# A change to a kernel

A Trainium2 kernel in raw Bass. Each change is traced through the code before it is run; then its result is given, and at the end why.

## The inputs

From the reference program:

~~~python
kernel_name = 'mk_sandwich_d1_jaxref_r8_0d0db9'
~~~

The reference program's inputs, by name, type and shape:

~~~text
L0_attn_x: float32 [4, 1024, 128]
L0_attn_segment_pos: int32 [8, 512]
L0_attn_a_param: float32 [128]
L0_attn_ig_w: float32 [8, 16, 16]
L0_attn_ig_b: float32 [8, 16]
L0_attn_ag_w: float32 [8, 16, 16]
L0_attn_ag_b: float32 [8, 16]
L0_ffn_gate_w: float32 [8, 128]
L0_ffn_expert_bias: float32 [8]
L0_ffn_w_up: float32 [8, 176, 128]
L0_ffn_w_down: float32 [8, 128, 176]
L0_ffn_shared_w_up: float32 [176, 128]
L0_ffn_shared_w_down: float32 [128, 176]
~~~

## The kernel

This version passes the check below.

~~~python
from contextlib import ExitStack
import concourse.bass as bass
from concourse import mybir
ALU = mybir.AluOpType
ACT = mybir.ActivationFunctionType
AX = mybir.AxisListType
F32 = mybir.dt.float32
BF16 = mybir.dt.bfloat16
I32 = mybir.dt.int32
P = 128
LN_EPS = 1e-5
MULT_FLOOR = 1e-7
PREFIX_FLOOR = 1e-7
LN_PREFIX_FLOOR = -16.11809565095832
RGLRU_C = 8.0
RSQRT_BITS = float(0x5F3759DF)
NEWTON_STEPS = 3
NEWTON_OPS = 3 * NEWTON_STEPS + 3
def sandwich_kernel(nc, x, a_param, ig_w, ig_b, ag_w, ag_b, gate_w, expert_bias,
                    w_up, w_down, shared_up, shared_down, out):
    B, T, D = x.shape
    H, BW, _ = ig_w.shape
    E, HID, _ = w_up.shape
    TOK = B * T
    NT = TOK // P
    GT = 4
    GW = GT * P
    NG = TOK // GW
    GPB = NG // B
    HT = E * HID // P
    SH = HID // 2
    NUP = HT + 2
    assert D == P and E * HID % P == 0 and NG == B * GPB and T == GPB * GW
    DOWN = []
    for j in range(HT):
        for e in range(E):
            lo, hi = max(0, e * HID - j * P), min(P, (e + 1) * HID - j * P)
            if lo < hi:
                DOWN.append((j, e, lo, hi))
    NBLK = len(DOWN)
    n_masked = sum((lo > 0) + (hi < P) for _, _, lo, hi in DOWN)
    UP_ORDER = [0, 1, 2, 3, HT, 4, 5, 6, HT + 1, *range(7, HT)]
    CHUNKS = [(0, 4), (4, 8), (8, 11), (11, NUP)]
    POOL_SQ = (1, 3, 4, 6, 7, 8, 9)
    POOL_SQ_0 = (1, 3, 4, 6, 8)
    SHARED = [k for k in range(NUP) if UP_ORDER[k] >= HT]
    def pool_squares(g):
        return POOL_SQ if g else POOL_SQ_0
    def n_pool(g):
        return sum(len(pool_squares(e)) for e in range(g + 1))
    NROUTER = 17
    NLN = 5
    ROUTE = [(0, 5), (5, 8), (8, 11), (11, NROUTER)]
    def ups_of(g, i):
        return [(g + 1, k) for k in range(*CHUNKS[i]) if g + 1 < NG]
    x_dram = x.rearrange("b (c p) d -> p (b c) d", p=P)
    out_dram = out.rearrange("b (c p) d -> p (b c) d", p=P)
    with ExitStack() as ctx:
        def sb(name, shape, dt=F32):
            return ctx.enter_context(nc.sbuf_tensor(name, shape, dt))
        def ps(name, shape, dt=F32):
            return ctx.enter_context(nc.psum_tensor(name, shape, dt))
        def sem(name):
            return ctx.enter_context(nc.semaphore(name))
        psT = ps("psT", [P, GT, P])
        psF = ps("psF", [P, 512])
        psU = ps("psU", [P, 2, 512])
        psZ = ps("psZ", [P, 2, E, P])
        logits = psF[:, P:2 * P].rearrange("p (t e) -> p t e", t=GT)[:, :, 0:E]
        ident = sb("ident", [P, P])
        identb = sb("identb", [P, P], BF16)
        wgx = sb("wgx", [P, P])
        wga = sb("wga", [P, P])
        gate_nat = sb("gate_nat", [E, P])
        gateT = sb("gateT", [P, E])
        ebias = sb("ebias", [P, E])
        rank = sb("rank", [P, E])
        gw_nat = sb("gw_nat", [P, 2, BW])
        head = sb("head", [P, H])
        cols = sb("cols", [P, 16])
        wup_nat = sb("wup_nat", [P, HT, P])
        wdn_nat = sb("wdn_nat", [P, E * HID])
        sup_nat = sb("sup_nat", [SH, 2, P])
        sdn_nat = sb("sdn_nat", [P, HID])
        wupT = sb("wupT", [P, HT, P], BF16)
        rows = sb("rows", [P, NBLK])
        wdT = sb("wdT", [P, NBLK, P], BF16)
        supT = sb("supT", [P, 2, SH])
        sdnT = sb("sdnT", [SH, 2, P])
        x_tok = sb("x_tok", [P, NT, P])
        xn_tok = sb("xn_tok", [P, 2, GT, P])
        xn3_tok = sb("xn3_tok", [P, 2, GT, P])
        xT = sb("xT", [P, NG, GW])
        gx = sb("gx", [P, NG, GW])
        la = sb("la", [P, B, T])
        mu = sb("mu", [P, NG, GW])
        Ls = sb("Ls", [P, T])
        qs = sb("qs", [P, B, T])
        hT = sb("hT", [P, 2, GW])
        x3T = sb("x3T", [P, 2, GW])
        x3b = sb("x3b", [P, 2, GW], BF16)
        gb = sb("gb", [P, 2, HT, GW], BF16)
        hs = sb("hs", [SH, 2, 2, GW])
        zs = sb("zs", [P, 2, E, P], BF16)
        fs = sb("fs", [P, 2, GT, P])
        ob = sb("ob", [P, 2, GT, P])
        st = sb("st", [P, NT, 6])
        mv = sb("mv", [P, 4, NT, 2])
        lnv = sb("lnv", [P, 4, NT])
        rstd = sb("rstd", [P, 4, NT])
        nmr = sb("nmr", [P, 4, NT])
        vn = sb("vn", [P, 3, NT])
        yn = sb("yn", [P, 3, NT])
        rn = sb("rn", [P, 3, NT])
        kk = sb("kk", [P, NT])
        er = sb("er", [P, 2, GT, E])
        rt = sb("rt", [P, 12, GT, E])
        rm = sb("rm", [P, 4, GT])
        w2 = sb("w2", [P, NT, E])
        laf = la[:, :, :].rearrange("p b (g n) -> p (b g) n", n=GW)
        zeroc, epsc, onec, igb, agb, apar, sp4, sp8 = (cols[:, i:i + 1] for i in range(8))
        spt = cols[:, 8:13]
        s_x = [sem(f"s_xload{g}") for g in range(NG)]
        s_wg0 = sem("s_wg0")
        s_gates = sem("s_gates")
        s_wrt = sem("s_wrt")
        s_wup = sem("s_wup")
        s_wdn = sem("s_wdn")
        s_wsh = sem("s_wsh")
        s_id0 = sem("s_id0")
        s_id = sem("s_id")
        s_idb = sem("s_idb")
        s_const = sem("s_const")
        s_rank = sem("s_rank")
        s_sp = sem("s_sp")
        s_spd = sem("s_spd")
        s_wt = sem("s_wt")
        s_we = sem("s_we")
        s_rows = sem("s_rows")
        s_nw = [sem(f"s_nw{k}") for k in range(3)]
        s_lnm = sem("s_lnm")
        s_dv = sem("s_dv")
        s_rv = sem("s_rv")
        s_ln = sem("s_ln")
        s_st = [sem(f"s_st{k}") for k in range(4)]
        s_r = [sem(f"s_r{k}") for k in range(4)]
        s_nm = [sem(f"s_nm{k}") for k in range(4)]
        s_xn0 = sem("s_xn0")
        s_xn = sem("s_xn")
        s_xn3 = sem("s_xn3")
        s_xp = sem("s_xp")
        s_xT = sem("s_xT")
        s_z = sem("s_z")
        s_t = sem("s_t")
        s_ta = sem("s_ta")
        s_a2 = sem("s_a2")
        s_la = sem("s_la")
        s_u = sem("s_u")
        s_ym = sem("s_ym")
        s_m = sem("s_m")
        s_n = sem("s_n")
        s_L = sem("s_L")
        s_lq = sem("s_lq")
        s_q = sem("s_q")
        s_h = sem("s_h")
        s_hp = sem("s_hp")
        s_x2 = sem("s_x2")
        s_x3p = sem("s_x3p")
        s_x3 = sem("s_x3")
        s_x3b = sem("s_x3b")
        s_rt = sem("s_rlog")
        s_er = sem("s_er")
        s_w = sem("s_w")
        s_up = sem("s_up")
        s_relu = sem("s_relu")
        s_sqd = sem("s_sqd")
        s_sqp = sem("s_sqp")
        s_down = sem("s_down")
        s_zs = sem("s_zs")
        s_f = sem("s_f")
        s_fe = sem("s_fe")
        s_y = sem("s_y")
        s_yp = sem("s_yp")
        s_kk = sem("s_kk")
        s_wgb = sem("s_wgb")
        s_o2 = sem("s_o2")
        s_out = [sem(f"s_out{k}") for k in range(2)]
        block = ctx.enter_context(nc.Block())
        def hidden(g, j):
            return gb[:, g % 2, j, :] if j < HT else hs[:, g % 2, j - HT, :]
        def tiles(g):
            return slice(g * GT, (g + 1) * GT)
        PREP = [("small", 0, 5), ("up", 0, 4), ("up", 4, 8), ("up", 8, HT), ("down", 0, 4), ("down", 4, 8),
                ("down", 8, HT)]
        UPS_A, UPS_B, UPS_C = range(0, 4), range(4, 6), range(6, NUP)
        psW = psF[:, :].rearrange("p (t d) -> p t d", d=P)
        @block.sync
        def _(sp):
            for g in range(NG):
                sp.dma_start(x_tok[:, tiles(g), :], x_dram[:, tiles(g), :]).then_inc(s_x[g], 16)
            sp.dma_start(wup_nat[:, :, :], w_up.rearrange("e h d -> (e h) d").rearrange("(j p) d -> p j d", p=P)
                         ).then_inc(s_wup, 16)
            sp.dma_start(wdn_nat[:, :].rearrange("d (e h) -> d e h", e=E), w_down.rearrange("e d h -> d e h")
                         ).then_inc(s_wdn, 16)
            sp.dma_start(sup_nat[:, :, :], shared_up.rearrange("(c p) d -> p c d", p=SH)).then_inc(s_wsh, 16)
            sp.dma_start(sdn_nat[:, :], shared_down).then_inc(s_wsh, 16)
            sp.dma_start(gate_nat[:, :], gate_w).then_inc(s_wrt, 16)
            sp.dma_start(ebias[:, :], expert_bias.rearrange("(o e) -> o e", o=1).broadcast_to([P, E])
                         ).then_inc(s_wrt, 16)
            for g in range(NG):
                sp.wait_ge(s_o2, g + 1)
                sp.dma_start(out_dram[:, tiles(g), :], ob[:, g % 2, :, :]).then_inc(s_out[g % 2], 16)
            for k in range(2):
                sp.wait_ge(s_out[k], 16 * NG // 2)
        @block.gpsimd
        def _(pool):
            nc.gpsimd.memset(head[:, :], 1.0).then_inc(s_wg0, 1)
            nc.gpsimd.memset(ident[:, :], 0.0).then_inc(s_id0, 1)
            pool.wait_ge(s_id0, 1)
            nc.gpsimd.affine_select(out=ident[:, :], in_=ident[:, :], compare_op=ALU.not_equal, fill=1.0, base=0,
                                    pattern=[[-1, P]], channel_multiplier=1).then_inc(s_id, 1)
            pool.wait_ge(s_wg0, 1)
            nc.gpsimd.affine_select(out=head[:, :], in_=head[:, :], compare_op=ALU.is_ge, fill=0.0, base=0,
                                    pattern=[[-BW, H]], channel_multiplier=1).then_inc(s_wg0, 1)
            pool.wait_ge(s_wg0, 2)
            nc.gpsimd.affine_select(out=head[:, :], in_=head[:, :], compare_op=ALU.is_ge, fill=0.0, base=BW - 1,
                                    pattern=[[BW, H]], channel_multiplier=-1).then_inc(s_wg0, 1)
            for e in range(E):
                nc.gpsimd.memset(rank[:, e:e + 1], float(E - e)).then_inc(s_rank, 1)
            nc.gpsimd.memset(rows[:, :], 1.0).then_inc(s_rows, 1)
            for n, (j, e, lo, hi) in enumerate(DOWN):
                if lo > 0:
                    pool.wait_ge(s_rows, 1)
                    nc.gpsimd.affine_select(out=rows[:, n:n + 1], in_=rows[:, n:n + 1], compare_op=ALU.is_ge,
                                            fill=0.0, base=-lo, pattern=[[0, 1]], channel_multiplier=1
                                            ).then_inc(s_rows, 1)
                if hi < P:
                    pool.wait_ge(s_rows, 1)
                    nc.gpsimd.affine_select(out=rows[:, n:n + 1], in_=rows[:, n:n + 1], compare_op=ALU.is_ge,
                                            fill=0.0, base=hi - 1, pattern=[[0, 1]], channel_multiplier=-1
                                            ).then_inc(s_rows, 1)
            def normalise(k, g, dst, done):
                pool.wait_ge(s_nm[k], g + 1)
                for i in range(GT):
                    t = g * GT + i
                    last = nc.gpsimd.tensor_scalar(dst[:, g % 2, i, :], x_tok[:, t, :], rstd[:, k, t:t + 1],
                                                   nmr[:, k, t:t + 1], ALU.mult, ALU.add)
                last.then_inc(done, 1)
            def gate_input(g):
                pool.wait_ge(s_u, g + 1)
                pool.wait_ge(s_m, g + 1)
                nc.gpsimd.tensor_tensor(gx[:, g, :], gx[:, g, :], mu[:, g, :], ALU.mult).then_inc(s_n, 1)
            def log_ratio(b):
                pool.wait_ge(s_L, b + 1)
                nc.gpsimd.tensor_tensor(qs[:, b, 1:T], Ls[:, 1:T], Ls[:, 0:T - 1], ALU.subtract).then_inc(s_lq, 1)
            for g in range(1, NG):
                if g == NLN:
                    for gg in range(GPB):
                        gate_input(gg)
                if g >= 2:
                    pool.wait_ge(s_xp, g - 1)
                normalise(0, g, xn_tok, s_xn)
            def squares(g, lo, hi):
                for k in pool_squares(g):
                    if lo <= k < hi:
                        pool.wait_ge(s_relu, NUP * g + k + 1)
                        v = hidden(g, UP_ORDER[k])
                        nc.gpsimd.tensor_tensor(v, v, v, ALU.mult).then_inc(s_sqp, 1)
            log_ratio(1)
            gate_input(GPB)
            squares(0, 0, NUP)
            log_ratio(2)
            for g in range(NG + 1):
                for i in range(GT):
                    c, d = g + 2, g - 1
                    if i == 2 and c < NG:
                        if c >= 2:
                            pool.wait_ge(s_x3p, c - 1)
                        normalise(2, c, xn3_tok, s_xn3)
                    if (g, i) == (2, 0):
                        log_ratio(3)
                    if i == 1 and g + 3 < NG:
                        gate_input(g + 3)
                    for e, k in ups_of(g, i):
                        if k in pool_squares(e):
                            pool.wait_ge(s_relu, NUP * e + k + 1)
                            v = hidden(e, UP_ORDER[k])
                            nc.gpsimd.tensor_tensor(v, v, v, ALU.mult).then_inc(s_sqp, 1)
                    if i == 3 and d >= 0:
                        pool.wait_ge(s_kk, d + 1)
                        pool.wait_ge(s_fe, GT * (d + 1))
                        for ii in range(2, GT):
                            u = d * GT + ii
                            v = fs[:, d % 2, ii, :]
                            last = nc.gpsimd.tensor_scalar(v, v, rstd[:, 3, u:u + 1], kk[:, u:u + 1],
                                                           ALU.mult, ALU.add)
                        last.then_inc(s_yp, 1)
                        pool.wait_ge(s_yp, d + 1)
                        pool.wait_ge(s_y, d + 1)
                        if d >= 2:
                            pool.wait_ge(s_out[d % 2], 16 * (d // 2))
                        nc.gpsimd.tensor_tensor(ob[:, d % 2, :, :], fs[:, d % 2, :, :], x_tok[:, tiles(d), :],
                                                ALU.add).then_inc(s_o2, 1)
        @block.scalar
        def _(act):
            nc.scalar.preload_act_table_set("natural_log_exp_and_others")
            act.dma_start(gw_nat[:, 0, :], ig_w.rearrange("h i j -> (h i) j")).then_inc(s_gates, 16)
            act.dma_start(gw_nat[:, 1, :], ag_w.rearrange("h i j -> (h i) j")).then_inc(s_gates, 16)
            act.dma_start(apar, a_param.rearrange("(d o) -> d o", o=1)).then_inc(s_gates, 16)
            act.dma_start(igb, ig_b.rearrange("h (j o) -> (h j) o", o=1)).then_inc(s_gates, 16)
            act.dma_start(agb, ag_b.rearrange("h (j o) -> (h j) o", o=1)).then_inc(s_gates, 16)
            lncount = [0]
            def inv_std(k, g):
                act.wait_ge(s_st[k], g + 1)
                nc.scalar.activation(lnv[:, k, tiles(g)], mv[:, k, tiles(g), 1], ACT.Ln, bias=epsc).then_inc(s_ln, 1)
                lncount[0] += 1
                act.wait_ge(s_ln, lncount[0])
                nc.scalar.activation(rstd[:, k, tiles(g)], lnv[:, k, tiles(g)], ACT.Exp,
                                     scale=-0.5).then_inc(s_r[k], 1)
            def evacuate(n):
                kind, lo, hi = PREP[n]
                act.wait_ge(s_wt, n + 1)
                src = psW
                if kind == "up":
                    nc.scalar.copy(wupT[:, lo:hi, :], src[:, 0:hi - lo, :]).then_inc(s_we, 1)
                elif kind == "down":
                    act.wait_ge(s_rows, 1 + n_masked)
                    for m, (j, e, _, _) in enumerate(DOWN):
                        if lo <= j < hi:
                            last = nc.scalar.activation(wdT[:, m, :], src[:, j - lo, :], ACT.Identity,
                                                        bias=zeroc, scale=rows[:, m:m + 1])
                    last.then_inc(s_we, 1)
                else:
                    nc.scalar.copy(supT[:, :, :], src[:, 0:2, 0:SH])
                    nc.scalar.copy(sdnT[:, :, :], src[0:SH, 2:4, :])
                    nc.scalar.copy(gateT[:, :], src[:, 0, SH:SH + E]).then_inc(s_we, 1)
            def copy_xT(g):
                act.wait_ge(s_xp, g + 1)
                nc.scalar.copy(xT[:, g, :], psU[:, g % 2, :]).then_inc(s_xT, 1)
            act.wait_ge(s_const, 1)
            inv_std(0, 0)
            inv_std(0, 1)
            act.wait_ge(s_gates, 16 * 5)
            nc.scalar.activation(spt[:, 0:1], apar, ACT.Abs).then_inc(s_sp, 1)
            act.wait_ge(s_sp, 1)
            nc.scalar.activation(spt[:, 1:2], spt[:, 0:1], ACT.Exp, scale=-1.0).then_inc(s_sp, 1)
            act.wait_ge(s_sp, 2)
            nc.scalar.activation(spt[:, 3:4], spt[:, 1:2], ACT.Ln, bias=onec).then_inc(s_sp, 1)
            inv_std(0, 2)
            copy_xT(0)
            inv_std(0, 3)
            copy_xT(1)
            inv_std(0, 4)
            act.wait_ge(s_spd, 5)
            nc.scalar.preload_act_table_set("exp_and_others")
            def gates(g):
                if 2 <= g + 1 < NG:
                    copy_xT(g + 1)
                act.wait_ge(s_z, g + 1)
                zx = psZ[:, g % 2, 0:4, :].rearrange("p e d -> p (e d)")
                za = psZ[:, g % 2, 4:8, :].rearrange("p e d -> p (e d)")
                nc.scalar.activation(laf[:, g, :], za, ACT.Tanh, bias=agb, scale=0.5).then_inc(s_ta, 1)
                nc.scalar.activation(gx[:, g, :], zx, ACT.Tanh, bias=igb, scale=0.5).then_inc(s_t, 1)
                act.wait_ge(s_ta, g + 1)
                nc.scalar.activation(mu[:, g, :], laf[:, g, :], ACT.Exp, bias=sp8, scale=sp8).then_inc(s_a2, 1)
            def multiplier(g):
                act.wait_ge(s_ym, g + 1)
                nc.scalar.activation(mu[:, g, :], mu[:, g, :], ACT.Ln, scale=-0.25).then_inc(s_lnm, 1)
                act.wait_ge(s_lnm, g + 1 - GPB)
                nc.scalar.activation(mu[:, g, :], mu[:, g, :], ACT.Exp, scale=0.5).then_inc(s_m, 1)
            def ratio(b):
                act.wait_ge(s_lq, b + 1)
                nc.scalar.activation(qs[:, b, 1:T], qs[:, b, 1:T], ACT.Exp).then_inc(s_q, 1)
            def relu(g, k):
                n = NUP * g + k
                act.wait_ge(s_up, n + 1)
                if g >= 2 and k == 0:
                    act.wait_ge(s_down, GT * (g - 1))
                if g >= 2 and k == SHARED[0]:
                    act.wait_ge(s_f, GT * (g - 1))
                rows = P if UP_ORDER[k] < HT else SH
                nc.scalar.activation(hidden(g, UP_ORDER[k]), psU[0:rows, n % 2, :], ACT.Relu).then_inc(s_relu, 1)
            def copy_x3(c):
                act.wait_ge(s_x3p, c + 1)
                if c >= 2:
                    act.wait_ge(s_up, NUP * (c - 1))
                flat = psT[:, :, :].rearrange("p t d -> p (t d)")
                nc.scalar.copy(x3T[:, c % 2, :], flat).then_inc(s_x3, 1)
                nc.scalar.copy(x3b[:, c % 2, :], flat).then_inc(s_x3b, 1)
            for g in range(GPB):
                gates(g)
                evacuate(g)
            nc.scalar.preload_act_table_set("sqrt_and_others")
            for g in range(GPB):
                act.wait_ge(s_ym, g + 1)
                nc.scalar.activation(mu[:, g, :], mu[:, g, :], ACT.Sqrt, scale=-0.25).then_inc(s_m, 1)
            nc.scalar.preload_act_table_set("exp_and_others")
            ratio(0)
            def exp_logits(c):
                act.wait_ge(s_rt, c + 1)
                if c >= 2:
                    act.wait_ge(s_w, c - 1)
                nc.scalar.activation(er[:, c % 2, :, :], logits, ACT.Exp, scale=-1.0).then_inc(s_er, 1)
            for q in range(GPB, NG):
                gates(q)
                if q == NG - 3:
                    copy_x3(0)
                if q < len(PREP) - 2:
                    evacuate(q)
                if q == NG - 2:
                    exp_logits(0)
            copy_x3(1)
            for k in UPS_A[:2]:
                relu(0, k)
            nc.scalar.preload_act_table_set("natural_log_exp_and_others")
            multiplier(GPB)
            ratio(1)
            for k in UPS_A[2:]:
                relu(0, k)
            for k in UPS_B:
                relu(0, k)
            for k in UPS_C:
                relu(0, k)
            exp_logits(1)
            for g in range(NG + 1):
                for i in range(GT):
                    t = GT * g + i
                    c, d = g + 2, g - 1
                    if i == 2 and c < NG:
                        inv_std(2, c)
                    if i == 2 and d >= 0:
                        inv_std(3, d)
                    ups = ups_of(g, i)
                    for e, k in ups[:2]:
                        relu(e, k)
                    if i == 0 and c < NG:
                        inv_std(1, c)
                    for e, k in ups[2:]:
                        relu(e, k)
                    if i == 3 and c < NG:
                        copy_x3(c)
                        act.wait_ge(s_rt, c + 1)
                    if 1 <= t <= NT:
                        u = t - 1
                        act.wait_ge(s_f, u + 1)
                        if u >= 2 * GT and u % GT == 0:
                            act.wait_ge(s_o2, u // GT - 1)
                        nc.scalar.copy(fs[:, (u // GT) % 2, u % GT, :], psF[:, 0:P]).then_inc(s_fe, 1)
                    if i == 3 and c < NG:
                        exp_logits(c)
                    if i == 0 and g + 3 < NG:
                        multiplier(g + 3)
                    if i == 1 and c % 2 == 1 and (c + 1) // 2 < B:
                        ratio((c + 1) // 2)
                    if i == 3 and d >= 0:
                        act.wait_ge(s_kk, d + 1)
                        for ii in range(2):
                            u = d * GT + ii
                            v = fs[:, d % 2, ii, :]
                            last = nc.scalar.activation(v, v, ACT.Identity, bias=kk[:, u:u + 1],
                                                        scale=rstd[:, 3, u:u + 1])
                        last.then_inc(s_y, 1)
        @block.tensor
        def _(pe):
            def prepare(n):
                kind, lo, hi = PREP[n]
                if n >= 1:
                    pe.wait_ge(s_we, n)
                dst = psW
                if kind == "up":
                    pe.wait_ge(s_wup, 16)
                    for j in range(lo, hi):
                        last = nc.tensor.transpose(dst[:, j - lo, :], wup_nat[:, j, :], ident[:, :])
                elif kind == "down":
                    pe.wait_ge(s_wdn, 16)
                    for j in range(lo, hi):
                        last = nc.tensor.transpose(dst[:, j - lo, :], wdn_nat[:, j * P:(j + 1) * P], ident[:, :])
                else:
                    pe.wait_ge(s_wsh, 32)
                    pe.wait_ge(s_wrt, 32)
                    for c in range(2):
                        nc.tensor.transpose(dst[:, c, 0:SH], sup_nat[:, c, :], ident[0:SH, 0:SH])
                        nc.tensor.transpose(dst[0:SH, 2 + c, :], sdn_nat[:, c * SH:(c + 1) * SH], ident[:, :])
                    last = nc.tensor.transpose(dst[:, 0, SH:SH + E], gate_nat[:, :], ident[0:E, 0:E])
                last.then_inc(s_wt, 1)
            def gates(g):
                pe.wait_ge(s_xT, g + 1)
                if g >= 2:
                    pe.wait_ge(s_t, g - 1)
                nc.tensor.matmul(psZ[:, g % 2, 0:4, :].rearrange("p e d -> p (e d)"), wgx[:, :], xT[:, g, :],
                                 start=True, stop=True)
                nc.tensor.matmul(psZ[:, g % 2, 4:8, :].rearrange("p e d -> p (e d)"), wga[:, :], xT[:, g, :],
                                 start=True, stop=True).then_inc(s_z, 1)
            def transpose_x(g):
                pe.wait_ge(s_xn if g else s_xn0, max(g, 1))
                if g >= 2:
                    pe.wait_ge(s_xT, g - 1)
                for i in range(GT):
                    last = nc.tensor.transpose(psU[:, g % 2, i * P:(i + 1) * P], xn_tok[:, g % 2, i, :], ident[:, :])
                last.then_inc(s_xp, 1)
            pe.wait_ge(s_id, 1)
            transpose_x(0)
            transpose_x(1)
            pe.wait_ge(s_wgb, 2)
            for g in range(GPB):
                gates(g)
                transpose_x(g + 2)
                prepare(g)
            def up(g, k):
                n = NUP * g + k
                if n == 0:
                    pe.wait_ge(s_we, PREP.index(("up", 8, HT)) + 1)
                if k == 0:
                    pe.wait_ge(s_x3b, g + 1)
                if n >= 2:
                    pe.wait_ge(s_relu, n - 1)
                else:
                    pe.wait_ge(s_xT, NG)
                j = UP_ORDER[k]
                if j < HT:
                    nc.tensor.matmul(psU[:, n % 2, :], wupT[:, j, :], x3b[:, g % 2, :],
                                     start=True, stop=True).then_inc(s_up, 1)
                else:
                    nc.tensor.matmul(psU[0:SH, n % 2, :], supT[:, j - HT, :], x3T[:, g % 2, :],
                                     start=True, stop=True).then_inc(s_up, 1)
            def down(t):
                g, i = divmod(t, GT)
                if i == 0:
                    pe.wait_ge(s_sqd, NUP * (g + 1) - n_pool(g))
                    pe.wait_ge(s_sqp, n_pool(g))
                if t >= 2:
                    pe.wait_ge(s_zs, t - 1)
                else:
                    pe.wait_ge(s_t, NG)
                if t == 0:
                    pe.wait_ge(s_we, len(PREP))
                m = 0
                started = set()
                while m < NBLK:
                    j, e, _, _ = DOWN[m]
                    both = m + 1 < NBLK and DOWN[m + 1][0] == j and DOWN[m + 1][1] // 4 == e // 4
                    c = 2 if both else 1
                    last = nc.tensor.matmul(psZ[:, t % 2, e:e + c, :].rearrange("p e d -> p (e d)"),
                                            gb[:, g % 2, j, i * P:(i + 1) * P],
                                            wdT[:, m:m + c, :].rearrange("p e d -> p (e d)"),
                                            start=e // 4 not in started, stop=m + c == NBLK, skip_group_check=True)
                    started.add(e // 4)
                    m += c
                last.then_inc(s_down, 1)
            def total(t):
                g, i = divmod(t, GT)
                if i == 0:
                    pe.wait_ge(s_sqp, n_pool(g))
                if i == GT - 1:
                    pe.wait_ge(s_er, min(g + 3, NG))
                pe.wait_ge(s_zs, t + 1)
                if t >= 1:
                    pe.wait_ge(s_fe, t)
                for e in range(E):
                    nc.tensor.matmul(psF[:, 0:P], identb[:, :], zs[:, t % 2, e, :], start=e == 0, stop=False)
                for c in range(2):
                    last = nc.tensor.matmul(psF[:, 0:P], hs[:, g % 2, c, i * P:(i + 1) * P], sdnT[:, c, :],
                                            start=False, stop=c == 1)
                last.then_inc(s_f, 1)
            def transpose_x3(c):
                pe.wait_ge(s_xn3, c + 1)
                pe.wait_ge(s_x2, max(c + 1, 2))
                if c == 1:
                    pe.wait_ge(s_x3b, 1)
                for ii in range(GT):
                    last = nc.tensor.transpose(psT[:, ii, :], xn3_tok[:, c % 2, ii, :], ident[:, :])
                last.then_inc(s_x3p, 1)
            def transpose_h(c):
                pe.wait_ge(s_h, c + 1)
                if c == 1:
                    pe.wait_ge(s_x2, 1)
                if c >= 2:
                    pe.wait_ge(s_x3b, c)
                for ii in range(GT):
                    last = nc.tensor.transpose(psT[:, ii, :], hT[:, c % 2, ii * P:(ii + 1) * P], ident[:, :])
                last.then_inc(s_hp, 1)
            def router_logits(c):
                pe.wait_ge(s_x3, c + 1)
                if c >= 1:
                    pe.wait_ge(s_er, c)
                if c >= 3:
                    pe.wait_ge(s_fe, GT * (c - 2) + 2)
                for ii in range(GT):
                    last = nc.tensor.matmul(logits[:, ii, :], x3T[:, c % 2, ii * P:(ii + 1) * P],
                                            gateT[:, :], start=True, stop=True)
                last.then_inc(s_rt, 1)
            transpose_h(0)
            for q in range(GPB, NG):
                gates(q)
                if q + 2 < NG:
                    transpose_x(q + 2)
                if q == NG - 3:
                    transpose_x3(0)
                if q < len(PREP) - 2:
                    prepare(q)
                if q == GPB + 1:
                    transpose_h(1)
                if q == NG - 2:
                    pe.wait_ge(s_we, len(PREP) - 2)
                    router_logits(0)
            transpose_x3(1)
            for k in UPS_A:
                up(0, k)
            pe.wait_ge(s_er, 1)
            prepare(len(PREP) - 2)
            for k in UPS_B:
                up(0, k)
            prepare(len(PREP) - 1)
            transpose_h(2)
            for k in UPS_C:
                up(0, k)
            pe.wait_ge(s_we, len(PREP))
            router_logits(1)
            pe.wait_ge(s_idb, 1)
            for g in range(NG + 1):
                for i in range(GT):
                    t = GT * g + i
                    c = g + 2
                    ups = ups_of(g, i)
                    if 0 <= t < NT:
                        down(t)
                    for e, k in ups[:2]:
                        up(e, k)
                    if i == 3 and c < NG:
                        transpose_x3(c)
                    if 1 <= t <= NT:
                        total(t - 1)
                    for e, k in ups[2:]:
                        up(e, k)
                    if i == 3 and c < NG:
                        router_logits(c)
                    if i == 3 and c + 1 < NG:
                        transpose_h(c + 1)
        @block.vector
        def _(dve):
            stc = [0]
            newton = [0, 0, 0]
            def bn(k, g, src):
                for i in range(GT):
                    last = nc.vector.bn_stats(st[:, g * GT + i, :], src(i))
                last.then_inc(s_dv, 1)
                stc[0] += 1
            def aggregate(k, g):
                dve.wait_ge(s_dv, stc[0])
                for i in range(GT):
                    last = nc.vector.bn_aggr(mv[:, k, g * GT + i, :], st[:, g * GT + i, :])
                last.then_inc(s_st[k], 1)
            def statistics(k, g, src):
                bn(k, g, src)
                aggregate(k, g)
            def neg_mean(k, g):
                dve.wait_ge(s_r[k], g + 1)
                return nc.vector.scalar_tensor_tensor(out=nmr[:, k, tiles(g)], in0=mv[:, k, tiles(g), 0], scalar=-1.0,
                                                      in1=rstd[:, k, tiles(g)], op0=ALU.mult, op1=ALU.mult
                                                      ).then_inc(s_nm[k], 1)
            def normalise(k, g, dst):
                for i in range(GT):
                    t = g * GT + i
                    last = nc.vector.tensor_scalar(dst[:, g % 2, i, :], x_tok[:, t, :], rstd[:, k, t:t + 1],
                                                   nmr[:, k, t:t + 1], ALU.mult, ALU.add)
                return last
            nc.vector.memset(zeroc, 0.0)
            nc.vector.memset(onec, 1.0)
            nc.vector.memset(epsc, LN_EPS).then_inc(s_const, 1)
            nc.vector.memset(qs[:, :, 0:1], 0.0)
            nc.vector.memset(Ls[:, 0:1], -LN_PREFIX_FLOOR)
            dve.wait_ge(s_id, 1)
            nc.vector.tensor_copy(identb[:, :], ident[:, :]).then_inc(s_idb, 1)
            def rsqrt_step(k, lo, hi, n):
                w = slice(lo * GT, hi * GT)
                v, y, r = vn[:, k, w], yn[:, k, w], rn[:, k, w]
                ts, stt = nc.vector.tensor_scalar, nc.vector.scalar_tensor_tensor
                scale = (-0.5) ** NEWTON_STEPS
                m, part = divmod(n - 2, 3)
                if n == 0:
                    dve.wait_ge(s_st[k], hi)
                    ins = ts(v, mv[:, k, w, 1], 1.0, LN_EPS, ALU.mult, ALU.add)
                else:
                    dve.wait_ge(s_nw[k], newton[k])
                if n == 1:
                    ins = ts(y.bitcast(I32), v.bitcast(I32), -0.5, RSQRT_BITS, ALU.mult, ALU.add)
                if 2 <= n < 2 + 3 * NEWTON_STEPS:
                    if part == 0:
                        ins = stt(out=r, in0=y, scalar=0.25 ** m, in1=y, op0=ALU.mult, op1=ALU.mult)
                    if part == 1:
                        ins = nc.vector.tensor_tensor(r, r, v, ALU.mult)
                    if part == 2:
                        ins = stt(out=y, in0=r, scalar=3.0, in1=y, op0=ALU.subtract, op1=ALU.mult)
                if n == 2 + 3 * NEWTON_STEPS:
                    ts(rstd[:, k, w], y, scale, None, ALU.mult).then_inc(s_r[k], hi - lo)
                    stt(out=nmr[:, k, w], in0=mv[:, k, w, 0], scalar=-scale, in1=y, op0=ALU.mult, op1=ALU.mult
                        ).then_inc(s_nm[k], hi - lo)
                else:
                    ins.then_inc(s_nw[k], 1)
                    newton[k] += 1
            def gate_constants():
                dve.wait_ge(s_gates, 16 * 5)
                dve.wait_ge(s_wg0, 3)
                for n, w in enumerate((wgx, wga)):
                    nc.vector.tensor_tensor(w[:, :].rearrange("p (h j) -> p h j", h=H),
                                            gw_nat[:, n, :].unsqueeze(1).broadcast_to([P, H, BW]),
                                            head[:, :].unsqueeze(2).broadcast_to([P, H, BW]), ALU.mult
                                            ).then_inc(s_wgb, 1)
                nc.vector.tensor_scalar(igb, igb, 0.5, None, ALU.mult).then_inc(s_spd, 1)
                nc.vector.tensor_scalar(agb, agb, 0.5, None, ALU.mult).then_inc(s_spd, 1)
                dve.wait_ge(s_sp, 3)
                nc.vector.scalar_tensor_tensor(out=spt[:, 4:5], in0=apar, scalar=0.0, in1=spt[:, 3:4],
                                               op0=ALU.max, op1=ALU.add).then_inc(s_spd, 1)
                dve.wait_ge(s_spd, 3)
                nc.vector.tensor_scalar(sp4, spt[:, 4:5], -RGLRU_C / 2, None, ALU.mult).then_inc(s_spd, 1)
                nc.vector.tensor_scalar(sp8, spt[:, 4:5], -RGLRU_C, None, ALU.mult).then_inc(s_spd, 1)
            for g in range(NG):
                dve.wait_ge(s_x[g], 16)
                statistics(0, g, lambda i: x_tok[:, g * GT + i, :])
                if 1 <= g <= NLN:
                    neg_mean(0, g - 1)
                if g == 1:
                    dve.wait_ge(s_nm[0], 1)
                    normalise(0, 0, xn_tok).then_inc(s_xn0, 1)
                if g == 2:
                    gate_constants()
            def prefix(b):
                dve.wait_ge(s_la, GPB * (b + 1))
                if b >= 1:
                    dve.wait_ge(s_lq, b)
                nc.vector.tensor_tensor_scan(Ls[:, 1:T], la[:, b, 0:T - 1], zeroc.broadcast_to([P, T - 1]),
                                             -LN_PREFIX_FLOOR, ALU.add, ALU.max).then_inc(s_L, 1)
            dve.wait_ge(s_spd, 5)
            def log_ratio(b):
                dve.wait_ge(s_L, b + 1)
                nc.vector.tensor_tensor(qs[:, b, 1:T], Ls[:, 1:T], Ls[:, 0:T - 1], ALU.subtract).then_inc(s_lq, 1)
            def gate_product(g, n):
                if n == 0:
                    dve.wait_ge(s_t, g + 1)
                    nc.vector.scalar_tensor_tensor(out=gx[:, g, :], in0=gx[:, g, :], scalar=1.0, in1=xT[:, g, :],
                                                   op0=ALU.add, op1=ALU.mult).then_inc(s_u, 1)
                if n == 1:
                    dve.wait_ge(s_a2, g + 1)
                    nc.vector.tensor_scalar(mu[:, g, :], mu[:, g, :], 1.0, -MULT_FLOOR, ALU.subtract,
                                            ALU.min).then_inc(s_ym, 1)
                if n == 2:
                    nc.vector.tensor_scalar(laf[:, g, :], laf[:, g, :], sp4, sp4, ALU.mult, ALU.add).then_inc(s_la, 1)
            def scan(c):
                b, half = divmod(c, GPB)
                dve.wait_ge(s_q, b + 1)
                dve.wait_ge(s_n, c + 1)
                if half:
                    dve.wait_ge(s_h, c)
                if c >= 2:
                    dve.wait_ge(s_hp, c - 1)
                nc.vector.tensor_tensor_scan(hT[:, c % 2, :], qs[:, b, half * GW:(half + 1) * GW], gx[:, c, :],
                                             hT[:, (c - 1) % 2, GW - 1:GW] if half else 0.0,
                                             ALU.mult, ALU.add).then_inc(s_h, 1)
            def square(e, k):
                dve.wait_ge(s_relu, NUP * e + k + 1)
                v = hidden(e, UP_ORDER[k])
                nc.vector.tensor_tensor(v, v, v, ALU.mult).then_inc(s_sqd, 1)
            def router(g, n):
                def R(n):
                    return rt[:, n, :, :]
                def over_e(v):
                    return v.unsqueeze(2).broadcast_to([P, GT, E])
                def over_t(v):
                    return v.unsqueeze(1).broadcast_to([P, GT, E])
                tt = nc.vector.tensor_tensor
                if n == 0:
                    dve.wait_ge(s_er, g + 1)
                    ins = nc.vector.tensor_scalar(R(0), er[:, g % 2, :, :], 1.0, None, ALU.add)
                else:
                    dve.wait_ge(s_rv, (NROUTER - 1) * g + n)
                if n == 1:
                    ins = nc.vector.reciprocal(R(1), R(0))
                if n == 2:
                    ins = tt(R(2), R(1), over_t(ebias[:, :]), ALU.add)
                pick, m = divmod(n - 3, 6)
                src, key, hot = 2 + 4 * pick, 3 + 4 * pick, 5 + 4 * pick
                if 3 <= n <= 13:
                    if m == 0:
                        ins = nc.vector.tensor_reduce(rm[:, 2 * pick, :], R(src), AX.X, ALU.max)
                    if m == 1:
                        ins = tt(R(key), R(src), over_e(rm[:, 2 * pick, :]), ALU.is_equal)
                    if m == 2:
                        ins = tt(R(key + 1), R(key), over_t(rank[:, :]), ALU.mult)
                    if m == 3:
                        ins = nc.vector.tensor_reduce(rm[:, 2 * pick + 1, :], R(key + 1), AX.X, ALU.max)
                    if m == 4:
                        ins = tt(R(hot), R(key + 1), over_e(rm[:, 2 * pick + 1, :]), ALU.is_equal)
                    if m == 5:
                        ins = nc.vector.scalar_tensor_tensor(out=R(6), in0=R(5), scalar=-3e38, in1=R(2),
                                                             op0=ALU.mult, op1=ALU.add)
                if n == 14:
                    ins = tt(R(10), R(5), R(9), ALU.add)
                if n == 15:
                    ins = tt(R(11), R(10), R(1), ALU.mult)
                if n == 16:
                    ins = tt(w2[:, tiles(g), :], R(11), R(11), ALU.mult)
                    ins.then_inc(s_w, 1)
                else:
                    ins.then_inc(s_rv, 1)
            def evacuate_down(n):
                _, lo, hi = PREP[n]
                dve.wait_ge(s_wt, n + 1)
                dve.wait_ge(s_rows, 1 + n_masked)
                for m, (j, e, _, _) in enumerate(DOWN):
                    if lo <= j < hi:
                        last = nc.vector.tensor_scalar(wdT[:, m, :], psW[:, j - lo, :], rows[:, m:m + 1], None,
                                                       ALU.mult)
                last.then_inc(s_we, 1)
            def add_residual(c):
                for ii in range(GT):
                    u = c * GT + ii
                    last = nc.vector.scalar_tensor_tensor(out=x_tok[:, u, :], in0=psT[:, ii, :],
                                                          scalar=rstd[:, 1, u:u + 1], in1=x_tok[:, u, :],
                                                          op0=ALU.mult, op1=ALU.add)
                last.then_inc(s_x2, 1)
            def h_statistics(c):
                dve.wait_ge(s_hp, c + 1)
                statistics(1, c, lambda ii: psT[:, ii, :])
            def x2_statistics(c):
                dve.wait_ge(s_x2, c + 1)
                statistics(2, c, lambda ii: x_tok[:, c * GT + ii, :])
            def gate_products(g):
                for n in range(3):
                    gate_product(g, n)
            gate_products(0)
            gate_products(1)
            prefix(0)
            log_ratio(0)
            for n in range(NEWTON_OPS // 2):
                rsqrt_step(0, NLN, NG, n)
            scan(0)
            for n in range(NEWTON_OPS // 2, NEWTON_OPS):
                rsqrt_step(0, NLN, NG, n)
            scan(1)
            h_statistics(0)
            for n in range(NEWTON_OPS):
                rsqrt_step(1, 0, 1, n)
            dve.wait_ge(s_r[1], 1)
            add_residual(0)
            x2_statistics(0)
            h_statistics(1)
            for n in range(NEWTON_OPS):
                rsqrt_step(2, 0, 1, n)
                rsqrt_step(1, 1, 2, n)
            dve.wait_ge(s_nm[2], 1)
            normalise(2, 0, xn3_tok).then_inc(s_xn3, 1)
            dve.wait_ge(s_r[1], 2)
            add_residual(1)
            gate_product(2, 0)
            x2_statistics(1)
            for n in range(NEWTON_OPS):
                rsqrt_step(2, 1, 2, n)
                if n in (2, 4):
                    gate_product(2, n // 2)
                if n in (6, 8, 10):
                    gate_product(3, n // 2 - 3)
            dve.wait_ge(s_nm[2], 2)
            normalise(2, 1, xn3_tok).then_inc(s_xn3, 1)
            prefix(1)
            gate_products(4)
            gate_products(5)
            gate_products(6)
            gate_products(7)
            scan(2)
            evacuate_down(len(PREP) - 2)
            for k in UPS_A:
                if k not in POOL_SQ_0:
                    square(0, k)
            dve.wait_ge(s_rank, E)
            dve.wait_ge(s_wrt, 32)
            for k in range(UPS_B[0], NUP):
                if k == UPS_B[-1]:
                    evacuate_down(len(PREP) - 1)
                    prefix(2)
                for n in range(2 * (k - UPS_B[0]), NROUTER if k == NUP - 1 else 2 * (k - UPS_B[0]) + 2):
                    router(0, n)
                if k not in POOL_SQ_0:
                    square(0, k)
            for g in range(NG + 1):
                for i in range(GT):
                    t = GT * g + i
                    c, d = g + 2, g - 1
                    steps = iter(range(*ROUTE[i]) if g + 1 < NG else ())
                    def route():
                        for n in steps:
                            router(g + 1, n)
                            break
                    if i == 3 and c + 1 < NG:
                        scan(c + 1)
                    if (g, i) == (1, 3):
                        prefix(3)
                    if i == 0 and c < NG:
                        dve.wait_ge(s_hp, c + 1)
                        bn(1, c, lambda ii: psT[:, ii, :])
                        route()
                        aggregate(1, c)
                    if i == 2 and c < NG:
                        neg_mean(2, c)
                    if i == 1 and c < NG:
                        neg_mean(1, c)
                        add_residual(c)
                        route()
                    if 0 <= t < NT:
                        dve.wait_ge(s_down, t + 1)
                        if i == 0:
                            dve.wait_ge(s_w, g + 1)
                        if t >= 2:
                            dve.wait_ge(s_f, t - 1)
                        nc.vector.tensor_tensor(zs[:, t % 2, :, :], psZ[:, t % 2, :, :],
                                                w2[:, t, :].unsqueeze(2).broadcast_to([P, E, P]),
                                                ALU.mult).then_inc(s_zs, 1)
                    if i == 3:
                        for e, k in ups_of(g, i):
                            if k not in pool_squares(e):
                                square(e, k)
                    if i == 1 and c < NG:
                        dve.wait_ge(s_x2, c + 1)
                        bn(2, c, lambda ii: x_tok[:, c * GT + ii, :])
                        route()
                        aggregate(2, c)
                    route()
                    if 2 <= t <= NT + 1:
                        u = t - 2
                        dve.wait_ge(s_fe, u + 1)
                        ins = nc.vector.bn_stats(st[:, u, :], fs[:, (u // GT) % 2, u % GT, :])
                        if u % GT == GT - 1:
                            ins.then_inc(s_dv, 1)
                            stc[0] += 1
                            route()
                            aggregate(3, d)
                    if i == 2 and d >= 0:
                        neg_mean(3, d)
                        route()
                        dve.wait_ge(s_nm[3], d + 1)
                        nc.vector.tensor_tensor(kk[:, tiles(d)], nmr[:, 1, tiles(d)], nmr[:, 3, tiles(d)],
                                                ALU.add).then_inc(s_kk, 1)
                    route()
                    for e, k in ups_of(g, i):
                        if i < 3 and k not in pool_squares(e):
                            square(e, k)
                            route()
                    for n in steps:
                        router(g + 1, n)
_INS = ['L0_attn_x', 'L0_attn_a_param', 'L0_attn_ig_w', 'L0_attn_ig_b', 'L0_attn_ag_w', 'L0_attn_ag_b',
        'L0_ffn_gate_w', 'L0_ffn_expert_bias', 'L0_ffn_w_up', 'L0_ffn_w_down', 'L0_ffn_shared_w_up',
        'L0_ffn_shared_w_down']
def kernel(**inputs):
    import numpy as _np
    import concourse.bacc as _bacc
    from concourse import mybir as _mybir
    from concourse.bass_utils import run_bass_kernel_spmd as _run
    nc = _bacc.Bacc("TRN2", target_bir_lowering=False, num_devices=1)
    arrays, args = {}, []
    for name in _INS:
        a = _np.ascontiguousarray(inputs[name])
        arrays[f"in_{name}_dram"] = a
        args.append(nc.dram_tensor(f"in_{name}_dram", a.shape, _mybir.dt.from_np(a.dtype), kind="ExternalInput").ap())
    shape = inputs['L0_attn_x'].shape
    args.append(nc.dram_tensor("out_0_dram", shape, _mybir.dt.float32, kind="ExternalOutput").ap())
    sandwich_kernel(nc, *args)
    r = _run(nc, [arrays], core_ids=[0])
    return r.results[0]["out_0_dram"]
~~~

## The check

Each version is built for the chip and then run in the instruction-level simulator with its race detector on. The run must end, and the outputs must be finite and agree with the reference within bounds. A version can fail by a data race, a semaphore race, a deadlock, NaN or inf, wrong values, a read of memory that it has not written, or a refusal by the build. The simulator fills memory that was never written with NaN and refuses most reads of bytes that still belong to an earlier tile.

## Change 1, to the kernel above

~~~diff
--- before.py
+++ after.py
@@ -48,9 +48,12 @@
         return POOL_SQ if g else POOL_SQ_0
     def n_pool(g):
         return sum(len(pool_squares(e)) for e in range(g + 1))
+    SCALED_ACT = (4, 0, 0, 0)
     NROUTER = 17
     NLN = 5
     ROUTE = [(0, 5), (5, 8), (8, 11), (11, NROUTER)]
+    def n_scaled(t):
+        return sum(SCALED_ACT[u % GT] > 0 for u in range(t + 1))
     def ups_of(g, i):
         return [(g + 1, k) for k in range(*CHUNKS[i]) if g + 1 < NG]
     x_dram = x.rearrange("b (c p) d -> p (b c) d", p=P)
@@ -177,6 +180,7 @@
         s_sqp = sem("s_sqp")
         s_down = sem("s_down")
         s_zs = sem("s_zs")
+        s_za = sem("s_za")
         s_f = sem("s_f")
         s_fe = sem("s_fe")
         s_y = sem("s_y")
@@ -430,6 +434,16 @@
                         inv_std(2, c)
                     if i == 2 and d >= 0:
                         inv_std(3, d)
+                    if t < NT and SCALED_ACT[i]:
+                        act.wait_ge(s_down, t + 1)
+                        if i == 0:
+                            act.wait_ge(s_w, g + 1)
+                        if t >= 2:
+                            act.wait_ge(s_f, t - 1)
+                        for e in range(E - SCALED_ACT[i], E):
+                            last = nc.scalar.activation(zs[:, t % 2, e, :], psZ[:, t % 2, e, :], ACT.Identity,
+                                                        bias=zeroc, scale=w2[:, t, e:e + 1])
+                        last.then_inc(s_za, 1)
                     ups = ups_of(g, i)
                     for e, k in ups[:2]:
                         relu(e, k)
@@ -530,6 +544,8 @@
                     pe.wait_ge(s_sqp, n_pool(g))
                 if t >= 2:
                     pe.wait_ge(s_zs, t - 1)
+                    if n_scaled(t - 2):
+                        pe.wait_ge(s_za, n_scaled(t - 2))
                 else:
                     pe.wait_ge(s_t, NG)
                 if t == 0:
@@ -554,6 +570,8 @@
                 if i == GT - 1:
                     pe.wait_ge(s_er, min(g + 3, NG))
                 pe.wait_ge(s_zs, t + 1)
+                if n_scaled(t):
+                    pe.wait_ge(s_za, n_scaled(t))
                 if t >= 1:
                     pe.wait_ge(s_fe, t)
                 for e in range(E):
@@ -911,8 +929,9 @@
                             dve.wait_ge(s_w, g + 1)
                         if t >= 2:
                             dve.wait_ge(s_f, t - 1)
-                        nc.vector.tensor_tensor(zs[:, t % 2, :, :], psZ[:, t % 2, :, :],
-                                                w2[:, t, :].unsqueeze(2).broadcast_to([P, E, P]),
+                        ev = E - SCALED_ACT[i]
+                        nc.vector.tensor_tensor(zs[:, t % 2, 0:ev, :], psZ[:, t % 2, 0:ev, :],
+                                                w2[:, t, 0:ev].unsqueeze(2).broadcast_to([P, ev, P]),
                                                 ALU.mult).then_inc(s_zs, 1)
                     if i == 3:
                         for e, k in ups_of(g, i):
~~~

### Trace

1. The hunks, in order.
 - `SCALED_ACT = (4, 0, 0, 0)` and `n_scaled(t)`, which counts tiles u ≤ t with u%4 == 0.
 - New semaphore `s_za`.
 - Scalar: at i == 0, waits on `s_down`, `s_w` and `s_f`, then four Identity activations `psZ[:, t%2, e, :]` → `zs[:, t%2, e, :]` for e = E-4..E-1, scaled by `w2[:, t, e:e+1]`; the last increments `s_za`.
 - Tensor `down`: for t ≥ 2, an extra wait on `s_za` at `n_scaled(t - 2)`.
 - Tensor `total`: an extra wait on `s_za` at `n_scaled(t)`.
 - Vector: the product covers only e in 0:ev, where ev = E - `SCALED_ACT[i]`.

2. Coverage of `zs`. The PSUM layout `psT`, `psF`, `psU` (2 banks), `psZ` must fit 8 banks, and `psZ[:, g % 2, 4:8, :]` takes 512 fp32, so E = 8 and one `psZ` slot is 8·128·4 = 4096 B, two banks. At i = 0, Vector does e 0..3 and Scalar does e 4..7. At i = 1, 2, 3, ev = 8, so Vector does all and `SCALED_ACT[i]` is 0, which skips the Scalar block. All eight e of each tile have a writer, including at t = 28 (g = 7, if NG = 8). The trips with g = NG are excluded by `t < NT`.

3. Bank conflict between Scalar and Vector? Both may read tile 4g at once. `psT` takes bank 0, `psF` 1, `psU` 2-3, `psZ` 4-7. Slot 0 (t = 4g is even) holds e 0..3 in bank 4 and e 4..7 in bank 5. The Trainium skill's PSUM page says two engines collide on one bank within a quadrant; here the split falls exactly on the bank line. Tensor may meanwhile write `down(4g+1)` in slot 1, banks 6-7. No shared bank.

4. Can Tensor overwrite slot 0 while Scalar still reads? The next writer is `down(4g+2)`. It waits `s_zs` ≥ 4g+1 and `s_za` ≥ `n_scaled(4g)` = g+1. For t = 2: `n_scaled(0)` = 1. For t = 6: `n_scaled(4)` = 2. For t = 30: `n_scaled(28)` = 8. Those values are reached only by the Scalar block for that very tile, so the read is over. For t = 3, `n_scaled(1)` = 1, harmless.

5. Does Scalar read `psZ` after the right matmuls? `act.wait_ge(s_down, t + 1)` with t = 4g needs 4g+1, and `s_down` is raised once per `down` on its last matmul. Matmuls complete in program order, so both banks are written.

6. `zs` hazards. Slot 0 at t = 4g was last read by `total(4g-2)`, whose end raises `s_f` to 4g-1; Scalar waits `s_f` ≥ t-1 = 4g-1. That also orders Vector's write of tile 4g-2, as `total(4g-2)` waited `s_zs`. In reverse, Vector writes e 4..7 of slot 0 at 4g+2 after `s_f` ≥ 4g+1, and `total(4g)` waited `s_za` ≥ `n_scaled(4g)` = g+1. Both directions are ordered. At t = 0 there is no earlier user.

7. Does `total(t)` see Scalar's half? For t = 0 it waits `s_za` ≥ 1, for t = 4 it waits 2, for t = 5 still 2. The increment sits only on the fourth activation; the Scalar queue is strict FIFO, so the earlier three precede it. `s_za` has a single incrementing engine and no clear, so no other increment can meet a wait.

8. Operands. `w2[:, t, e:e+1]` is an fp32 [P,1] scale; `zeroc` a [P,1] bias. The writer of `w2` is Vector `router(g,16)`, which raises `s_w`; Scalar waits g+1. For t = 0 that is `router(0,16)` before the loop. `zeroc` was set by Vector before `s_const`, which Scalar awaited at its start. Each tile has its own `w2` column, never rewritten. Scalar may read fp32 PSUM, and its bf16 output goes to SBUF, so the 4-byte rule for PSUM writes does not apply. Identity computes scale·in + bias, the same product. Identity is a cheap filler function like copy, and the loop already uses it without a table change; a load is inserted where one is needed.

9. Deadlock from the earlier Scalar wait? At (g,0) Scalar now waits for `down(4g)` before its relus, `inv_std(1, c)`, the `fs` copy and `multiplier(g + 3)`. What does `down(4g)` need? All squares of group g: their relus came from `ups_of(g-1, i)` in the previous four Scalar trips, all issued. `s_zs` ≥ 4g-1 means Vector's tile 4g-2. `s_za` at `n_scaled(4g-2)` = g, from Scalar's trip 4(g-1). None needs later Scalar work.

10. Earlier Tensor work ahead of `down(4g)`, in trip (g-1,3) with c = g+1: `total(4g-2)` needs `s_fe` 4g-2, while Scalar's copy at trip 4g-1 gives 4g-1. `router_logits(g+1)` needs `s_fe` ≥ 4(g-1)+2 = 4g-2, also done. `transpose_h(g+2)` needs `scan(g+2)`, hence `gate_input(g+2)` on Pool at (g-1,1), hence `multiplier(g+2)` at Scalar (g-1,0), done. It also needs `s_x3b` from `copy_x3(g+1)`, done at (g-1,3). `ratio` for batch b = (g+2)/2 was issued at (g-1,1). No loop back.

11. `s_w` ≥ g+1 needs Vector to finish `router(g, ...)` in trip (g-1,3). That needs `s_er` g+1 from an exponent issued at (g-2,3) or before the loop, and Vector's `bn_stats` on u = 4g-3 needs `s_fe` 4g-2, available. Its product for tile 4g-1 needs `s_down` 4g and `s_f` 4g-2, both Tensor work of earlier trips; its squares wait on relus already issued.

12. `s_f` ≥ 4g-1: the Scalar copy of u = 4g-2 at trip 4g-1 already waited on it, so it adds nothing new. First trip: `s_down` 1 needs `s_we` at 7, supplied by Vector's second `evacuate_down`, and all of `relu(0, k)`, issued before the loop; `router_logits(1)` precedes it and feeds `exp_logits(1)`, which Scalar has already passed. Vector's trip (g,0) work before its product (`s_hp`, `bn`, one `route`) needs no Scalar work of that trip, so nothing circles.

13. Space: no new tile, one more semaphore among roughly a hundred.

14. Weighing. The riskiest access is Scalar's read of bank 5 against the refill by `down(4g+2)`; `pe.wait_ge(s_za, n_scaled(t - 2))` closes it. The next risk, a cycle through the early Scalar wait, was followed back on Tensor, Vector and Pool without finding one. The forecast is that the version passes.

Verdict before the run: it passes the check (chance of passing: 92 in 100).

### Result

The version passed the check.

## Why change 1 passed

A near version failed with a data race:

~~~text
PsumBankConflict: PSUM bank conflict (core 0): DVE READ(psZ) and the earlier Activation READ(psZ) both use PSUM bank 5, partitions 0-31, and nothing orders them: the earlier instruction is Activation instruction #88 and engine DVE is only synchronized with Activation instructions through #87.
Prior Instruction I-574 : ACT Activation wait:S[s_w]>=1 out=[dt.bfloat16@zs_set+896:[[2048, 128], [1, 128]]] in=[dt.float32@psZ_set+896:[[2048, 128], [1, 128]], dt.float32@cols_set:[[16, 128], [1, 1]], dt.float32@w2_set+7:[[256, 128], [1, 1]], 0] func=ActivationFunctionType.Identity  update:S[s_za]++1
[cut]
~~~

From that version to this one:

~~~diff
--- before.py
+++ after.py
@@ -49,5 +49,5 @@
     def n_pool(g):
         return sum(len(pool_squares(e)) for e in range(g + 1))
-    SCALED_ACT = (1, 2, 2, 1)
+    SCALED_ACT = (4, 0, 0, 0)
     NROUTER = 17
     NLN = 5
~~~

The weakest place is the pair of reads of `psZ` at i == 0. Scalar and Vector both wait only on `s_down` for the tile (with `s_w` and `s_f`), so nothing orders one read against the other.

`psZ` follows `psT` (bank 0), `psF` (bank 1) and `psU` (banks 2-3). Slot 0 is therefore e 0..3 in bank 4 and e 4..7 in bank 5. With `SCALED_ACT = (4, 0, 0, 0)`, Vector's `0:ev` ends at e 3 and Scalar starts at e 4, so the unordered reads never share a bank. At i = 1, 2, 3 Scalar reads nothing of `psZ`. Refilling slot 0 is held by `pe.wait_ge(s_za, n_scaled(t - 2))`.

The near version had `(1, 2, 2, 1)`. Its message shows a Scalar read at `psZ_set+896`, which is e 7 of slot 0, with `w2_set+7` naming tile 0. There ev was 7, so Vector also read e 4..6 in bank 5. The Vector instruction is cut, but it is likely tile 0's product, since Vector's later reads of slot 0 follow a `down` that waits for `s_za`.

The rule comes from the message and agrees with the Trainium skill's PSUM page: two engines on one bank and quadrant collide, reads against reads included, even at disjoint columns. The chip was not run.

The trace in hindsight. The forecast was right. Step 3 decided it: the split between e 3 and e 4 "falls exactly on the bank line", and the near version's bank 5 confirms its layout, since column 896 lies 3584 bytes into `psZ`, past the first 2048. Step 4 holds for the refill: `n_scaled(28)` counts tiles 0, 4, up to 28, which is 8. Steps 9 to 12 on deadlock are borne out in the simulator by a run that ended. Step 8 left table loads to the build; the pass settles the values in the simulator only.

To carry over. When the evacuation of one PSUM tile is split by columns between Scalar and Vector in the same quadrants, with no order between them, compute the bank of each engine's first and last column: disjoint columns are not enough, and the cut must fall on a 2 KiB bank boundary.
